# Edge-weight phase: new schedule for the per-tile logit, cell-index and value steps on VectorE within the select loop

A Trainium2 kernel in raw Bass, reviewed for correctness before it was run.

## The reference

~~~python
import numpy as np
import jax
import jax.numpy as jnp
def _softmax(x, axis=-1):
    return jax.nn.softmax(x, axis=axis)
def _gelu(x):
    return jax.nn.gelu(x, approximate=True)
def _silu(x):
    return jax.nn.silu(x)
def _sigmoid(x):
    return jax.nn.sigmoid(x)
def _layernorm(x, axis=-1, eps=1e-05):
    m = jnp.mean(x, axis=axis, keepdims=True)
    v = jnp.var(x, axis=axis, keepdims=True)
    return (x - m) / jnp.sqrt(v + eps)
def _scatter_add(tgt, idx, src, axis=0):
    return tgt.at[idx].add(src)
def _segment_sum(src, seg, n):
    return jax.ops.segment_sum(src, seg, n)
kernel_name = 'mk_gnn_preln_d2_gnn_r16_c100aa'
def setup_inputs(seed: int=0):
    np.random.seed(seed)
    _w = jnp.asarray
    def _rec_inputs():
        import jax
        import jax.numpy as jnp
        _gk = jax.random.key(seed)
        x = -0.000202 + 1 * jax.random.normal(jax.random.fold_in(_gk, 1), (6250, 128), jnp.float32)
        src = jax.random.randint(jax.random.fold_in(_gk, 2), (200000,), 0, 6250, jnp.int32)
        dst = jax.random.randint(jax.random.fold_in(_gk, 3), (200000,), 0, 6250, jnp.int32)
        _o = jnp.argsort(dst, stable=True)
        src = src[_o]
        dst = dst[_o]
        return (x, src, dst)
    x, src, dst = _rec_inputs()
    def _L0_gnn_setup():
        import jax, jax.numpy as jnp
        import numpy as np
        N_NODES = 3125
        N_EDGES = 50000
        D_IN = 128
        D_OUT = 128
        key = jax.random.key(seed)
        ks = jax.random.split(key, 6)
        x = jax.random.normal(ks[0], (N_NODES, D_IN), dtype=jnp.float32)
        edge_index = jax.random.randint(ks[1], (2, N_EDGES), 0, N_NODES, dtype=jnp.int32)
        s1 = 1.0 / np.sqrt(2 * D_IN)
        s2 = 1.0 / np.sqrt(D_IN)
        W1 = jax.random.normal(ks[2], (2 * D_IN, D_IN), dtype=jnp.float32) * s1
        b1 = jnp.zeros((D_IN,), dtype=jnp.float32)
        W2 = jax.random.normal(ks[3], (D_IN, 1), dtype=jnp.float32) * s2
        b2 = jnp.zeros((1,), dtype=jnp.float32)
        Wl = jax.random.normal(ks[4], (D_IN, D_OUT), dtype=jnp.float32) * s2
        bl = jnp.zeros((D_OUT,), dtype=jnp.float32)
        return {'x': x, 'edge_index': edge_index, 'W1': W1, 'b1': b1, 'W2': W2, 'b2': b2, 'Wl': Wl, 'bl': bl}
    _L0_gnn_all = _L0_gnn_setup()
    _L0_gnn_in = {k: v for k, v in _L0_gnn_all.items() if k in ('W1', 'b1', 'W2', 'b2', 'Wl', 'bl')}
    del _L0_gnn_all
    def _L1_gnn_setup():
        import jax, jax.numpy as jnp
        import numpy as np
        N_NODES = 3125
        N_EDGES = 37500
        D_IN = 128
        D_HID = 128
        NUM_LAYERS = 4
        def _graph_conv(x, src, dst, W, b, R, num_nodes):
            agg = jax.ops.segment_max(x[src], dst, num_segments=num_nodes)
            agg = jnp.where(jnp.isneginf(agg), 0.0, agg)
            return agg @ W + b + x @ R
        key = jax.random.key(seed)
        ks = jax.random.split(key, 8)
        x = jax.random.normal(ks[0], (N_NODES, D_IN), dtype=jnp.float32)
        edge_index = jax.random.randint(ks[1], (2, N_EDGES), 0, N_NODES, dtype=jnp.int32)
        s = 0.05
        W1 = jax.random.normal(ks[2], (D_IN, D_HID), dtype=jnp.float32) * s
        b1 = jnp.zeros((D_HID,), dtype=jnp.float32)
        R1 = jax.random.normal(ks[3], (D_IN, D_HID), dtype=jnp.float32) * s
        W2 = jax.random.normal(ks[4], (D_HID, D_HID), dtype=jnp.float32) * s
        b2 = jnp.zeros((D_HID,), dtype=jnp.float32)
        R2 = jax.random.normal(ks[5], (D_HID, D_HID), dtype=jnp.float32) * s
        return {'x': x, 'edge_index': edge_index, 'W1': W1, 'b1': b1, 'R1': R1, 'W2': W2, 'b2': b2, 'R2': R2}
    _L1_gnn_all = _L1_gnn_setup()
    _L1_gnn_in = {k: v for k, v in _L1_gnn_all.items() if k in ('W1', 'b1', 'R1', 'W2', 'b2', 'R2')}
    del _L1_gnn_all
    return {'x': x, 'src': src, 'dst': dst, 'L0_gnn_W1': _L0_gnn_in['W1'], 'L0_gnn_b1': _L0_gnn_in['b1'], 'L0_gnn_W2': _L0_gnn_in['W2'], 'L0_gnn_b2': _L0_gnn_in['b2'], 'L0_gnn_Wl': _L0_gnn_in['Wl'], 'L0_gnn_bl': _L0_gnn_in['bl'], 'L1_gnn_W1': _L1_gnn_in['W1'], 'L1_gnn_b1': _L1_gnn_in['b1'], 'L1_gnn_R1': _L1_gnn_in['R1'], 'L1_gnn_W2': _L1_gnn_in['W2'], 'L1_gnn_b2': _L1_gnn_in['b2'], 'L1_gnn_R2': _L1_gnn_in['R2']}
def reference(x, src, dst, L0_gnn_W1, L0_gnn_b1, L0_gnn_W2, L0_gnn_b2, L0_gnn_Wl, L0_gnn_bl, L1_gnn_W1, L1_gnn_b1, L1_gnn_R1, L1_gnn_W2, L1_gnn_b2, L1_gnn_R2):
    import jax
    import jax.numpy as jnp
    def _L0_gnn_ref(x, edge_index, W1, b1, W2, b2, Wl, bl):
        import jax, jax.numpy as jnp
        import numpy as np
        N_NODES = 3125
        N_EDGES = 50000
        D_IN = 128
        D_OUT = 128
        row, col = (edge_index[0], edge_index[1])
        n, d = x.shape
        xc = x[row]
        xn = x[col]
        h = jax.nn.relu(xc @ W1[:d] + xn @ W1[d:] + b1)
        mask = jax.nn.sigmoid(h @ W2 + b2)[:, 0]
        seg_sum = jax.ops.segment_sum(mask, row, num_segments=n)
        w = mask / (seg_sum[row] + 1e-09)
        agg = jax.ops.segment_sum(w[:, None] * xn, row, num_segments=n)
        deg = jax.ops.segment_sum(jnp.ones_like(mask), row, num_segments=n)
        out_emb = jnp.where((deg > 0)[:, None], 0.5 * x + 0.5 * agg, x)
        return jax.nn.relu(out_emb @ Wl + bl)
    def _L1_gnn_ref(x, edge_index, W1, b1, R1, W2, b2, R2):
        import jax, jax.numpy as jnp
        import numpy as np
        N_NODES = 3125
        N_EDGES = 37500
        D_IN = 128
        D_HID = 128
        NUM_LAYERS = 4
        def _graph_conv(x, src, dst, W, b, R, num_nodes):
            agg = jax.ops.segment_max(x[src], dst, num_segments=num_nodes)
            agg = jnp.where(jnp.isneginf(agg), 0.0, agg)
            return agg @ W + b + x @ R
        src, dst = (edge_index[0], edge_index[1])
        n = x.shape[0]
        h = jax.nn.relu(_graph_conv(x, src, dst, W1, b1, R1, n))
        for _ in range(NUM_LAYERS - 1):
            h = jax.nn.relu(_graph_conv(h, src, dst, W2, b2, R2, n))
        return h
    edge_index = jnp.stack([src, dst])
    h = jnp.maximum(_layernorm(x, axis=-1), 0.0)
    x = x + _L0_gnn_ref(h, edge_index, L0_gnn_W1, L0_gnn_b1, L0_gnn_W2, L0_gnn_b2, L0_gnn_Wl, L0_gnn_bl)
    h = jnp.maximum(_layernorm(x, axis=-1), 0.0)
    x = x + _L1_gnn_ref(h, edge_index, L1_gnn_W1, L1_gnn_b1, L1_gnn_R1, L1_gnn_W2, L1_gnn_b2, L1_gnn_R2)
    return x
_drawn_inputs = setup_inputs
def setup_inputs(seed=0):
    import zlib
    import numpy as np
    out = dict(_drawn_inputs(seed))
    spreads = {'L0_gnn_b1': (0.0, 0.8),
     'L0_gnn_bl': (0.0, 0.1),
     'L1_gnn_b1': (0.0, 0.571),
     'L1_gnn_b2': (0.0, 0.1)}
    factors = {'L0_gnn_W1': 8.0, 'L0_gnn_W2': 8.0}
    for name, (base, spread) in spreads.items():
        noise = np.random.default_rng([zlib.crc32(name.encode()), seed]).standard_normal(out[name].shape)
        drawn = base * np.exp(spread * noise) if base else spread * noise
        out[name] = jnp.asarray(drawn.astype(out[name].dtype))
    for name, factor in factors.items():
        out[name] = (out[name] * factor).astype(out[name].dtype)
    return out
~~~

## The kernel before

This version passed the check below.

Parts that the change does not touch are left out, as marked.

~~~python
import numpy as np
from contextlib import ExitStack
import concourse.bass as bass
from concourse import mybir
from concourse.alu_op_type import AluOpType as ALU
F32 = mybir.dt.float32
BF16 = mybir.dt.bfloat16
I32 = mybir.dt.int32
U8 = mybir.dt.uint8
I16 = mybir.dt.int16
F8 = mybir.dt.float8e4
ACT = mybir.ActivationFunctionType
AX = mybir.AxisListType
P = 128
NODES = 6250
EDGES = 200000
D = 128
TILES = -(-NODES // P)
NODES_PAD = TILES * P
LAST_ROWS = NODES - (TILES - 1) * P
PAD_NODE = NODES_PAD - 1
SUB = 8
CHUNKS = 2 * SUB * -(-EDGES // (P * 2 * SUB))
EDGES_PAD = P * CHUNKS
SUBS = CHUNKS // SUB
FULL_PARTS = EDGES // CHUNKS
REST = EDGES - FULL_PARTS * CHUNKS
assert FULL_PARTS == P - 1 and REST > 0 and PAD_NODE >= NODES
GROUP = 4
BLOCK = 64
NEAR = 32
LTILES = TILES + 1
SLOTS_MAX = EDGES + GROUP + EDGES // P + (GROUP + 1) * TILES + 2 * BLOCK
ZERO_ROW = NODES_PAD
TABLE_ROWS = NODES_PAD + P
BUCKETS = P
HEAD, TAIL = 4, 3
PASS = HEAD + TAIL
PASSES = TILES // PASS
assert PASSES * PASS == TILES
INFO = 4
PICK_AT = INFO + NEAR
OWN_B_AT = PICK_AT + TILES
OWN_H_AT = OWN_B_AT + D
RECORD = OWN_H_AT + D
NO_CODE = (1 << 13) - 1
assert NO_CODE // P > TILES
PITCH_BITS = 13
PITCH = 1 << PITCH_BITS
assert PITCH > ZERO_ROW + BLOCK
SPARE_GROUP = SLOTS_MAX // GROUP + 1
SLOT_GROUPS = SPARE_GROUP + BLOCK // GROUP
NEAR_ROUNDS = NEAR // 8
PICK_ROUNDS = -(-TILES // 8)
CLEARS, EARLY_CLEARS, CLEARS_AHEAD = 4 * TILES, 80, 4
BANK = 512
RANGES = 7
RANGE = TILES // RANGES
RCOLS = RANGE * P
assert RANGE * RANGES == TILES and BANK < RCOLS <= 2 * BANK and RANGE == PASS
CAP_BY_RANK = ((25, 16, 15, 14) + (13,) * 2 + (12,) * 3 + (11,) * 4 + (10,) * 5 + (9,) * 6 + (8,) * 6 + (7,) * 5
# ... lines 62 to 65 left out
CAP = tuple(CAP_BY_RANK[rank_of_place(u)] for u in range(TILES))
CAP_ALL = sum(CAP)
FIRST = tuple(sum(CAP[0:u]) for u in range(TILES))
TINY = 1e-30
# ... lines 70 to 85 left out
def gnn(nc, x_in, src_in, dst_in, w1_in, b1_in, w2_in, b2_in, wl_in, bl_in,
        gw1_in, gb1_in, gr1_in, gw2_in, gb2_in, gr2_in, out):
    def dram(name, shape, dt=F32):
        return nc.dram_tensor(name, shape, dt).ap()
# ... lines 90 to 104 left out
    with ExitStack() as whole:
        def tensors(ctx, tag=""):
            def sb(name, shape, dt=F32):
                return ctx.enter_context(nc.sbuf_tensor(name + tag, shape, dt))
            def ps(name, shape, dt=F32):
                return ctx.enter_context(nc.psum_tensor(name + tag, shape, dt))
            def sem(name):
                return ctx.enter_context(nc.semaphore(name + tag))
# ... lines 113 to 146 left out
        G_OFF, N_BLOCKS, B_OFF, QUICK_OFF, BODIES, SLOW = (
# ... lines 148 to 298 left out
        HALVES = ((0, 0, HEAD), (1, HEAD, TAIL))
# ... lines 300 to 311 left out
        with nc.cleanup_on_exit(), ExitStack() as ctx:
# ... lines 313 to 438 left out
            def _(dve):
# ... lines 440 to 451 left out
                own.wait()
                own.did(dve.tensor_reduce(most[:, :], degree[:, :], AX.X, ALU.max))
                dve.wait_ge(x_loaded, 32)
                for t in range(TILES):
# ... lines 456 to 489 left out
                def note_picks():
                    own.did(dve.tensor_scalar(lo_up[:, :, :], least[:, :, :], -1.0, float(P), ALU.mult, ALU.add))
                    own.wait()
                    own.did(dve.tensor_scalar(record[:, :, PICK_AT:OWN_B_AT].rearrange("p t s -> p s t"),
                                              lo_up[:, :, :], 0.0, None, ALU.max))
                    own.did(dve.tensor_scalar(is_picked[:, :, :], lo_up[:, :, :], 0.0, None, ALU.is_gt))
                    own.did(dve.tensor_tensor(lo_up[:, :, :], lo_up[:, :, :],
# ... lines 497 to 501 left out
                def drop_picks(t, r, but):
# ... lines 503 to 505 left out
                    listed.did(dve.match_replace(work[e][r % 2][:, :], picked[:, t, 8 * r:8 * r + 8],
                                                 work[e][1 - r % 2][:, :] if r else listed_up[:, t, :], 0.0))
                FIRST_WORK = (PICK_ROUNDS - 1) % 2
                def count_left(t, but):
# ... lines 510 to 513 left out
                def find(t, r, but):
                    listed.wait(but)
                    listed.did(dve.max(top[t % 2][:, 8 * r:8 * r + 8], work[t % 2][(FIRST_WORK + r) % 2][:, :]))
                def remove(t, r, but):
                    e, of = t % 2, (FIRST_WORK + r) % 2
# ... lines 519 to 521 left out
                def list_end(t, n, but):
                    e = t % 2
                    listed.wait(but)
                    if n == 0:
                        listed.did(dve.tensor_scalar(empty[e][:, :], top[e][:, :], 0.0, float(ZERO_ROW + 1),
                                                     ALU.is_equal, ALU.mult))
                    else:
                        listed.did(dve.scalar_tensor_tensor(record[:, t, INFO:INFO + NEAR], top[e][:, :],
                                                            -1.0, empty[e][:, :], ALU.add, ALU.add))
# ... lines 531 to 555 left out
                listed.wait()
                own.did(dve.tensor_reduce(most_load[:, :], load[:, :], AX.X, ALU.max))
                own.wait()
                own.did(dve.tensor_scalar(most_load[:, :], most_load[:, :], float(BLOCK - NEAR), None, ALU.add))
                own.wait()
                own.did(dve.tensor_tensor(most[:, :], most[:, :], most_load[:, :], ALU.max))
                own.wait()
                dve.sem_inc(most_made, 1)
                dve.wait_ge(most_spread, 1)
                own.did(dve.tensor_reduce(slow[:, :], all_most[:, :], AX.X, ALU.max))
                own.wait()
                own.did(dve.tensor_scalar(slow[:, :], slow[:, :], float(BLOCK), None, ALU.is_gt))
# ... lines 568 to 677 left out
        with ExitStack() as ctx:
# ... lines 679 to 739 left out
            def _(dve):
# ... lines 741 to 760 left out
                own.wait()
                own.did(dve.tensor_scalar(far, far, 0.0, None, ALU.max))
                own.wait()
                dve.sem_inc(deg_made, 1)
                dve.wait_ge(deg_turned, 1)
                own.did(dve.tensor_reduce(most[:, :], deg_t[:, :], AX.X, ALU.max))
                own.wait()
                ceil_div(slice(0, 1), GROUP)
                ceil_div(slice(1, 2), BLOCK)
                own.did(dve.tensor_copy(counts[:, 0:1], counts_i[:, 0:1]))
                own.did(dve.tensor_scalar(counts[:, 1:2], counts_i[:, 1:2], 1.0, None, ALU.max))
                own.wait()
                dve.sem_inc(counts_made, 1)
# ... lines 774 to 780 left out
                bodies = tile_info[:, BODIES:BODIES + 1]
                own.did(dve.tensor_scalar(bodies, bodies, 1.0, None, ALU.max))
                own.wait()
                own.did(dve.tensor_scalar(quick_f[:, :], quick_f[:, :], fast[0:1, :], None, ALU.mult))
# ... lines 785 to 794 left out
        BLOCKS_MAX = TILES + EDGES // BLOCK + 1
        with ExitStack() as ctx:
            sb, ps, sem = tensors(ctx)
            at = sb("l_at", [P, 1])
            left = sb("l_left", [P, 1])
            where = sb("l_where", [P, 1], I32)
# ... lines 801 to 818 left out
            def _(dve):
                def body(t, blocks, before):
                    base = t * 2 + before * 6 + 1
                    dve.wait_ge(v_did, base)
                    dve.tensor_copy(at[:, :], row_info[:, bass.ds(t, 1), 0]).then_inc(v_did, 1)
                    dve.tensor_copy(left[:, :], row_info[:, bass.ds(t, 1), 1]).then_inc(v_did, 1)
                    with dve.Fori(0, blocks) as b:
                        n = before + b
                        done = base + b * 6 + 2
                        dve.wait_ge(v_did, done)
                        dve.tensor_scalar(where[:, :], at[:, :], float(EDGES_PAD - BLOCK), None,
                                          ALU.min).then_inc(v_did, 1)
                        dve.wait_ge(v_did, done + 1)
                        dve.sem_inc(where_made, 1)
                        dve.tensor_scalar(at[:, :], at[:, :], float(BLOCK), None, ALU.add).then_inc(v_did, 1)
                        dve.tensor_scalar(valid[:, :], iota_block[:, :], left[:, :], None,
                                          ALU.is_lt).then_inc(v_did, 1)
# ... lines 836 to 865 left out
            def _(sp):
                def body(t, blocks, before):
                    first = tile_value(sp, G_OFF, t, SLOTS_MAX // GROUP - BLOCK // GROUP)
                    with sp.Fori(0, blocks) as b:
                        n = before + b
                        sp.wait_ge(block_written, n * 32 + 1)
                        turn(sp, turns)
                        sp.wait_ge(block_laid, n + 2)
                        at_group = nc.s_assert_within(
                            first + b * (BLOCK // GROUP), 0, (SLOTS_MAX - BLOCK) // GROUP,
                            skip_runtime_bounds_check_because="SLOTS_MAX bounds all tiles' slots")
                        sp.dma_start(slots[:, bass.ds(at_group * GROUP, BLOCK)],
                                     laid[:, :]).then_inc(block_written, 16)
                        sp.dma_start(slot_tile[:, bass.ds(at_group, BLOCK // GROUP)],
                                     tile_ids[0:1, bass.ds(t, 1), :].squeeze(1)).then_inc(block_written, 16)
                with is_slow(sp):
                    sp.sem_inc(block_written, 1)
                    tile_loop(sp, body)
                    total = tile_value(sp, B_OFF, LTILES - 1, BLOCKS_MAX)
                    sp.wait_ge(block_written, total * 32 + 33)
                    turn(sp, turns)
        SELECTS = RANGES * TILES
        CHUNK = RANGE
        CHUNKS_OF = TILES // CHUNK
        AT_END = SELECTS
        def ring_places(tiles, ring, flows):
            places, recent, at = [], [], 0
            for n in range(tiles):
                size = CAP[n % TILES]
                if at + size > ring:
                    at = 0
                under = [m for m, first, end in recent if first < at + size and at < end]
                recent = [r for r in recent if not (r[1] < at + size and at < r[2])] + [(n, at, at + size)]
                places.append((at, max(under + [n - flows]) + 1))
                at += size
            return places
        def landed_counts(tiles, flows):
            sums, counts = [0] * flows, []
            for n in range(tiles):
                sums[n % flows] += 16 * CAP[n % TILES]
                counts.append(sums[n % flows])
            return counts
        def reduced_at(u, lag):
            n = -(-sum(CAP[0:u + 1]) * SELECTS // CAP_ALL) + lag
            return n if n < SELECTS - 1 else AT_END
        A_RING, A_FLOWS, A_LAG, A_BEHIND, A_PICKS = 38, 10, 5, 5, 6
        A_PLACES, A_LANDED = ring_places(TILES, A_RING, A_FLOWS), landed_counts(TILES, A_FLOWS)
        WEIGHED_AT = tuple(reduced_at(u, A_LAG) for u in range(TILES))
        VALUED_AT = tuple(at + 3 if at + 3 < SELECTS else AT_END for at in WEIGHED_AT)
        TURN_AT = (5, 10)
        COLS, A_HIDDEN = 4, 5
        WIDTH = P // COLS
        FOURS = TILES // COLS * COLS
        MASK_AT = ((1, 4, 6), (3, 7, 9))
        whole_mask = ExitStack()
        mask_r = whole_mask.enter_context(nc.sbuf_tensor("mask_r", [P, TILES, TILES], F32))
        with nc.cleanup_on_exit(), ExitStack() as ctx:
            sb, ps, _ = tensors(ctx)
            sem = nc.alloc_semaphore
            own_b = sb("a_own_b", [P, TILES + 1, D])
            minus_bt = sb("a_minus_bt", [P, NODES_PAD])
            source = [sb(f"a_source{e}", [P, CHUNK, D]) for e in range(2)]
            parts = sb("a_parts", [P, TILES, 3, D], BF16)
            pick_row = [sb(f"a_pick_row{e}", [P, RCOLS], BF16) for e in range(A_PICKS)]
            choice = [sb(f"a_choice{e}", [P, CHUNK, RCOLS], F8) for e in range(3)]
            hidden = [sb(f"a_hidden{e}", [P, RCOLS]) for e in range(A_HIDDEN)]
            mask_t = sb("a_mask_t", [P, RCOLS])
            ring = sb("a_ring", [P, A_RING, D])
            value = sb("a_value", [P, CAP_ALL])
            same = sb("a_same", [P, CAP_ALL + 1])
            inner = sb("a_inner", [P, CAP_ALL])
            run = sb("a_run", [P, CAP_ALL])
            to_node = sb("a_to_node", [P, CAP_ALL])
            spare = sb("a_spare", [P, CAP_ALL])
            cell = sb("a_cell", [P, CAP_ALL], I32)
            row_at = sb("a_row_at", [P, TILES], I32)
            far_rows = sb("a_far_rows", [P, GROUP, D])
            far_slots = sb("a_far_slots", [P, GROUP], I32)
            far_tile = sb("a_far_tile", [1, 1], I32)
            far_logit = sb("a_far_logit", [P, GROUP])
            far_value = sb("a_far_value", [P, GROUP])
            far_cell = sb("a_far_cell", [P, GROUP], I32)
            w2_col = sb("a_w2_col", [P, 2 * WIDTH - 1])
            minus_w2 = sb("a_minus_w2", [P, P])
            w2_row = sb("a_w2_row", [P, D])
            b2 = sb("a_b2", [P, 1])
            wide = [ps(f"a_wide{q}", [P, 2 * BANK]) for q in range(2)]
            logits = ps("a_logits", [P, 2 * BANK])
            turned = ps("a_turned", [P, HEAD, D])
            mask_turned = ps("a_mask_turned", [P, HEAD, P])
            w2_clear = sem("a_w2_clear")
            own_loaded = [sem(f"a_own_loaded{a}") for a in range(RANGES)]
            own_turned = sem("a_own_turned")
            bt_made = sem("a_bt_made")
            source_loaded = [sem(f"a_source_loaded{e}") for e in range(2)]
            rest_made = sem("a_rest_made")
            parts_made = sem("a_parts_made")
            pick_loaded = [sem(f"a_pick_loaded{e}") for e in range(A_PICKS)]
            choice_made = sem("a_choice_made")
            choice_stored = [sem(f"a_choice_stored{e}") for e in range(3)]
# ... lines 966 to 970 left out
            masks_copied = sem("a_masks_copied")
            landed = [sem(f"a_landed{f}") for f in range(A_FLOWS)]
            rows_did = sem("a_rows_did")
            cells_did = sem("a_cells_did")
# ... lines 975 to 1038 left out
            def _(pool):
                def gather_tile(u):
                    at, after = A_PLACES[u]
                    if after > 0:
                        pool.wait_ge(logit_made, after)
                    for j in range(CAP[u]):
                        pool.indirect_dma_start(ring[:, at + j, :], None, table_a,
                                                bass.IndirectOffsetOnAxis(near[:, u, j:j + 1], 0)
                                                ).then_inc(landed[u % A_FLOWS], 16)
                def store_tile(u):
                    pool.wait_ge(value_made, u + 1)
                    for j in range(FIRST[u], FIRST[u] + CAP[u]):
                        pool.indirect_dma_start(mask_cells, bass.IndirectOffsetOnAxis(cell[:, j:j + 1], 0),
                                                value[:, j:j + 1], None).then_inc(cells_stored, 16)
                for u in range(TILES + A_BEHIND):
                    if u < TILES:
                        gather_tile(u)
                    if u >= A_BEHIND:
                        store_tile(u - A_BEHIND)
                bodies = bodies_of(pool)
                pool.sem_inc(far_used, 1)
# ... lines 1060 to 1077 left out
            def _(act):
                def load_pick(n):
                    a, s, e = n // TILES, n % TILES, n % A_PICKS
                    if n >= A_PICKS:
                        act.wait_ge(choice_made, n - A_PICKS + 1)
                    act.dma_start(pick_row[e][:, :], bc(picks[s:s + 1, a * RCOLS:(a + 1) * RCOLS], [P, RCOLS])
                                  ).then_inc(pick_loaded[e], 16)
                def convert(c, m):
                    if m == 0:
                        act.wait_ge(source_loaded[c % 2], (c // 2 + 1) * 16)
                    else:
                        act.wait_ge(rest_made, 2 * c + m)
                    act.copy(parts[:, c * CHUNK:(c + 1) * CHUNK, m, :], source[c % 2][:, :, :]).then_inc(parts_made, 1)
# ... lines 1091 to 1100 left out
                def weigh_tile(u):
                    mine = slice(FIRST[u], FIRST[u] + CAP[u])
                    act.wait_ge(logit_made, u + 1)
                    act.activation(value[:, mine], value[:, mine], ACT.Sigmoid, bias=b2[:, :]
                                   ).then_inc(weight_made, 1)
                for n in range(A_PICKS):
                    load_pick(n)
                for half in HALVES:
# ... lines 1109 to 1111 left out
                act.wait_ge(w_loaded, (3 + 3) * 16)
                for n in range(SELECTS):
                    a, s = n // TILES, n % TILES
                    c, m = s // CHUNK + 1, s % CHUNK
                    if a == 0 and c < CHUNKS_OF and m in (0, 2, 4):
                        convert(c, m // 2)
                    if n + A_PICKS < SELECTS:
                        load_pick(n + A_PICKS)
                    if a < RANGES - 1 and s in TURN_AT:
                        negate_own(a + 1, *HALVES[TURN_AT.index(s)])
                    if a and s == 2:
                        make_masks(a - 1)
                    for u in range(TILES):
                        if n == WEIGHED_AT[u] + 1:
                            weigh_tile(u)
                for u in range(TILES):
                    if WEIGHED_AT[u] + 1 >= SELECTS:
                        weigh_tile(u)
                make_masks(RANGES - 1)
# ... lines 1131 to 1137 left out
            def _(pe):
# ... lines 1139 to 1187 left out
                pe.wait_ge(w2_clear, 2)
                for n in range(SELECTS):
                    a, s = n // TILES, n % TILES
                    select(n)
# ... lines 1192 to 1197 left out
                    if a < RANGES - 1 and s in TURN_AT:
                        turn_own(a + 1, *HALVES[TURN_AT.index(s)])
                    for half, at in zip(HALVES, MASK_AT):
                        if a and s == at[1]:
                            turn_masks(a - 1, *half)
                dot(RANGES - 1, FOURS, TILES - FOURS)
# ... lines 1204 to 1206 left out
            def _(dve):
# ... lines 1208 to 1213 left out
                def compare(n):
                    m, s = n // CHUNK, n % CHUNK
                    dve.wait_ge(pick_loaded[n % A_PICKS], (n // A_PICKS + 1) * 16)
                    if s == 0 and m >= 3:
                        dve.wait_ge(selected, CHUNK * (m - 2))
                        dve.wait_ge(choice_stored[m % 3], m // 3 * 16)
                    dve.tensor_scalar(choice[m % 3][:, s, :], pick_row[n % A_PICKS][:, :], one_up[:, :], None,
                                      ALU.is_equal, saturate=False).then_inc(choice_made, 1)
                def take(n):
# ... lines 1223 to 1228 left out
                    dve.tensor_tensor(hidden[n % A_HIDDEN][:, :], wide[n % 2][:, 0:RCOLS],
                                      minus_bt[:, a * RCOLS:(a + 1) * RCOLS], ALU.max).then_inc(taken, 1)
                def copy_masks(a, h, first, count):
                    u = a * RANGE + first
                    dve.wait_ge(masks_turned, 2 * a + h + 1)
                    by_four = mask_turned[:, 0:count, :].rearrange("p c (g r) -> p c r g", r=WIDTH)
                    for g in range(COLS):
                        dve.tensor_scalar(mask_r[:, u:u + count, 0:FOURS].rearrange("p c (r g) -> p c r g", g=COLS)[:, :, :, g],
                                          by_four[:, :, 0:FOURS // COLS, g], TINY, None, ALU.max)
                    dve.tensor_scalar(mask_r[:, u:u + count, FOURS:TILES], mask_turned[:, 0:count, FOURS // COLS:FOURS // COLS + 1],
                                      TINY, None, ALU.max).then_inc(masks_copied, 1)
                def find_cells():
                    cells.did(dve.memset(inner[:, :], 1.0))
# ... lines 1242 to 1261 left out
                    cells.did(dve.tensor_tensor(to_node[:, :], to_node[:, :], spare[:, :], ALU.subtract))
                    cells.wait()
                    cells.did(dve.scalar_tensor_tensor(to_node[:, :], to_node[:, :], fast[:, :], inner[:, :], ALU.mult,
                                                       ALU.mult))
                    cells.wait()
                    cells.did(dve.tensor_tensor(cell[:, :], to_node[:, :], spare[:, :], ALU.add))
                    cells.wait()
                    for u in range(TILES):
                        mine = slice(FIRST[u], FIRST[u] + CAP[u])
                        cells.did(dve.tensor_tensor(cell[:, mine], cell[:, mine],
                                                    bc(row_at[:, u:u + 1], [P, CAP[u]]), ALU.bitwise_or))
                    cells.wait()
                def weigh_tile(u):
                    at, size = A_PLACES[u][0], CAP[u]
                    full, mine = [P, size, D], ring[:, at:at + size, :]
                    dve.wait_ge(landed[u % A_FLOWS], A_LANDED[u])
                    if u % RANGE == 0:
                        dve.wait_ge(own_loaded[u // RANGE], 16)
                    rows.did(dve.tensor_tensor(mine, mine, bc(own_b[:, u:u + 1, :], full), ALU.add))
                    rows.wait()
                    rows.did(dve.scalar_tensor_tensor(mine, mine, 0.0, bc(w2_row[:, :].unsqueeze(1), full),
                                                      ALU.max, ALU.mult))
                    rows.wait()
                    dve.tensor_reduce(value[:, FIRST[u]:FIRST[u] + size], mine, AX.X, ALU.add).then_inc(logit_made, 1)
                def value_tile(u):
                    mine = slice(FIRST[u], FIRST[u] + CAP[u])
                    dve.wait_ge(weight_made, u + 1)
                    dve.scalar_tensor_tensor(value[:, mine], value[:, mine], TINY, run[:, mine], ALU.max, ALU.mult
                                             ).then_inc(value_made, 1)
                dve.memset(w2_col[:, :], 0.0).then_inc(w2_clear, 1)
                split(0, 0)
                for n in range(3):
                    compare(n)
                split(0, 1)
                dve.wait_ge(w_loaded, (3 + 3) * 16)
                dve.tensor_scalar(minus_w2[:, :], bc(w2_col[:, WIDTH - 1:WIDTH], [P, P]), -1.0, None, ALU.mult
                                  ).then_inc(w2_clear, 1)
                for n in range(SELECTS):
                    a, s = n // TILES, n % TILES
                    if n + 3 < SELECTS:
                        compare(n + 3)
                    take(n)
                    c = s // CHUNK + 1
                    if a == 0 and c < CHUNKS_OF and s % CHUNK in (0, 2):
                        split(c, s % CHUNK // 2)
                    if n == CHUNK:
                        find_cells()
                    for half, at in zip(HALVES, MASK_AT):
                        if a and s == at[2]:
                            copy_masks(a - 1, *half)
                    for u in range(TILES):
                        if n == WEIGHED_AT[u]:
                            weigh_tile(u)
                        if n == VALUED_AT[u]:
                            value_tile(u)
                for u in range(TILES):
                    if WEIGHED_AT[u] == AT_END:
                        weigh_tile(u)
                for u in range(TILES):
                    if VALUED_AT[u] == AT_END:
                        value_tile(u)
                for half in HALVES:
                    copy_masks(RANGES - 1, *half)
                bodies = bodies_of(dve)
                dve.sem_inc(far_did, 1)
                with dve.Fori(0, bodies) as j:
                    did = j * 4 + 1
                    dve.wait_ge(far_loaded, j * 32 + 32)
                    turn(dve, turns)
                    tile = dve.value_load(far_tile[0:1, 0:1], min_val=0, max_val=TILES - 1)
                    for e in range(2):
                        dve.wait_ge(far_gathered[e], j * 32 + 32)
                    dve.wait_ge(far_did, did)
                    full = [P, GROUP, D]
                    dve.tensor_tensor(far_rows[:, :, :], far_rows[:, :, :], bc(own_b[:, bass.ds(tile, 1), :], full),
                                      ALU.add).then_inc(far_did, 1)
                    dve.tensor_tensor(far_cell[:, :], far_slots[:, :],
                                      bc(row_at[:, bass.ds(tile, 1)], [P, GROUP]), ALU.bitwise_or
                                      ).then_inc(far_did, 1)
                    dve.wait_ge(far_did, did + 2)
                    turn(dve, turns)
                    dve.scalar_tensor_tensor(far_rows[:, :, :], far_rows[:, :, :], 0.0,
                                             bc(w2_row[:, :].unsqueeze(1), full), ALU.max, ALU.mult
                                             ).then_inc(far_did, 1)
                    dve.wait_ge(far_did, did + 3)
                    turn(dve, turns)
                    dve.tensor_reduce(far_logit[:, :], far_rows[:, :, :], AX.X, ALU.add).then_inc(far_did, 1)
                    dve.wait_ge(far_did, did + 4)
                    dve.sem_inc(far_logits_made, 1)
                    dve.wait_ge(far_weighed, j + 1)
                    turn(dve, turns)
                    dve.tensor_scalar(far_value[:, :], far_value[:, :], TINY, None, ALU.max).then_inc(far_valued, 1)
        BLOCKS = SELECTS
        M_RING = 8
        SCALED = 6
        AHEAD = 4
        FIN_AT = (3, 5, 8, 14)
        ROWS_AT = 24
        ROWS_STORED = 16 * RANGE
        PILED = tuple(u for u in range(TILES) if u % 3 != 2)
        STRAIGHT = tuple(u for u in range(TILES) if u not in PILED)
        def piled_by(k):
            return k // TILES * len(PILED) + sum(u <= k % TILES for u in PILED)
        with ExitStack() as ctx:
# ... lines 1366 to 1418 left out
            def _(sp):
                sp.dma_start(wl[:, :], wl_in).then_inc(w_loaded, 16)
                sp.dma_start(bl[:, :], bl_in.rearrange("(o n) -> o n", o=1)).then_inc(w_loaded, 16)
                def load_fin(cb):
# ... lines 1423 to 1427 left out
                    if cb < RANGES - 1:
                        sp.dma_start(x[e][:, :, :], x_in[cb * RCOLS:(cb + 1) * RCOLS, :].rearrange(
                            "(t p) f -> p t f", p=P)).then_inc(fin_loaded[e], 16)
                    else:
                        sp.wait_ge(x_clear, 1)
                        first = cb * RCOLS
# ... lines 1434 to 1533 left out
            def _(dve):
# ... lines 1535 to 1551 left out
                def heap(k):
                    cb, u, e = k // TILES, k % TILES, k % M_RING
                    dve.wait_ge(mass_loaded[e], (k // M_RING + 1) * 16)
                    if u == PILED[0]:
                        if cb >= 2:
                            dve.wait_ge(totals_made, cb - 1)
                        dve.tensor_copy(pile[cb % 2][:, :], flat[e][:, :]).then_inc(piled, 1)
                    else:
                        dve.wait_ge(piled, piled_by(k) - 1)
                        dve.tensor_tensor(pile[cb % 2][:, :], pile[cb % 2][:, :], flat[e][:, :], ALU.add
                                          ).then_inc(piled, 1)
                def embed(cb):
                    e = cb % 2
                    dve.wait_ge(totals_made, cb + 1)
                    dve.wait_ge(multiplied, (cb + 1) * TILES)
                    dve.wait_ge(fin_loaded[e], cb // 2 * 32 + (32 if cb < RANGES - 1 else 48))
                    if cb:
                        dve.wait_ge(product_made, cb)
# ... lines 1570 to 1581 left out
                def join(cb):
                    e = cb % 2
                    dve.wait_ge(product_made, cb + 1)
                    own.did(dve.scalar_tensor_tensor(x[e][:, :, :], product[e][:, 0:RANGE, :], 0.0, x[e][:, :, :],
                                                     ALU.max, ALU.add))
                    own.wait()
                    dve.sem_inc(joined, 1)
# ... lines 1589 to 1626 left out
        LAYERS = 4
        RING = 56
        FLOWS = 10
        LAG = 5
        STEP = 4
        OWN_AT = (TILES - 10, TILES - 6)
        FAR_TILES = 4
        FAR_AT = TILES + 3
        PLACES, LANDED = ring_places(LAYERS * TILES, RING, FLOWS), landed_counts(LAYERS * TILES, FLOWS)
        REDUCED_AT = tuple(reduced_at(u, LAG) for u in range(TILES))
        def halved_sizes(size):
            sizes = []
            while size > 1:
                sizes.append(size)
                size -= size // 2
            return tuple(sizes)
        HALVED = tuple(halved_sizes(CAP[u]) for u in range(TILES))
        def halved_at():
            places, end = [], 0
            for u in range(TILES):
                first = REDUCED_AT[u]
                mine = [first + step for step in range(len(HALVED[u]))]
                mine[-1] = max(mine[-1], end)
                end = mine[-1]
                places.append(tuple(n if n < SELECTS - 1 else AT_END for n in mine))
            return tuple(places)
        HALVED_AT = halved_at()
        STAGED_AT = tuple(HALVED_AT[a * RANGE + RANGE - 1][-1] for a in range(RANGES))
        assert all(at + 4 * STEP < (a + 1) * TILES + OWN_AT[0] for a, at in enumerate(STAGED_AT[0:RANGES - 1]))
        assert REDUCED_AT[FAR_TILES - 1] <= FAR_AT < STAGED_AT[0]
        assert sum(CAP[0:FAR_TILES]) <= RING and REDUCED_AT[RANGES * RANGE - TAIL - 1] <= AT_END
        assert all(at + 5 * STEP < SELECTS for at in STAGED_AT[0:RANGES - 1]) and STAGED_AT[RANGES - 1] == AT_END
        with ExitStack() as ctx:
            sb, ps, sem = tensors(ctx)
# ... lines 1661 to 1722 left out
            def _(sp):
# ... lines 1724 to 1747 left out
                def load_own(layer, a):
                    no, first = (a, D) if layer == 0 else (RANGES + a, 0)
                    if layer == 0 and a >= 2:
                        sp.wait_ge(own_turned, 2 * (a - 1))
# ... lines 1752 to 1779 left out
            def _(pool):
                def node_of(u):
                    return bass.IndirectOffsetOnAxis(row_info[:, u, 2:3], 0)
                def gather_tile(layer, u):
                    n = layer * TILES + u
                    at, after = PLACES[n]
                    if after > 0:
                        pool.wait_ge(reduced, after)
                    for j in range(CAP[u]):
                        pool.indirect_dma_start(ring[:, at + j, :], None, table1[layer % 2],
                                                bass.IndirectOffsetOnAxis(near[:, u, j:j + 1], 0)
                                                ).then_inc(landed[n % FLOWS], 16)
# ... lines 1792 to 1879 left out
            def _(pe):
# ... lines 1881 to 1930 left out
                def turn_back(layer, a, h, first, count):
                    no = range_no(layer, a)
                    u = a * RANGE + first
                    pe.wait_ge(h_made, 2 * no + h + 1)
                    pe.wait_ge(best_made, 2 * no + (h + 1 if a == RANGES - 1 else 2))
                    if h:
                        pe.wait_ge(new_made, 2 * no + 1)
# ... lines 1938 to 1962 left out
            def _(dve):
# ... lines 1964 to 1968 left out
                def take(layer, n):
# ... lines 1970 to 1976 left out
                    else:
                        dve.wait_ge(taken, no - 1)
                        dve.tensor_tensor(side[:, :], side[:, :], found, ALU.max).then_inc(taken, 1)
                def merge(layer, a):
                    no = range_no(layer, a)
                    dve.wait_ge(taken, (no + 1) * TILES)
                    if no:
                        dve.wait_ge(product_made, 2 * no)
                    dve.tensor_tensor(best_t[:, :], even[:, :], odd[:, :], ALU.max).then_inc(merged, 1)
                halves = Count(dve, halved)
                last_half = {}
# ... lines 1988 to 2005 left out
                def join_far(layer, a, h, first, count):
# ... lines 2007 to 2009 left out
                    dve.tensor_tensor(staged[no % 2][:, tiles, :], staged[no % 2][:, tiles, :],
                                      far[:, u:u + count, :], ALU.max).then_inc(staged_made, 1)
                def join_turned(layer, a, h, first, count):
                    no = range_no(layer, a)
# ... lines 2014 to 2028 left out
                def find_far(layer):
                    did = bodies * (3 * layer) + (layer + 1)
                    with dve.Fori(0, bodies) as j:
# ... lines 2032 to 2037 left out
                        dve.tensor_tensor(pairs[:, :, :], far_rows[:, 0:2, :], far_rows[:, 2:4, :],
                                          ALU.max).then_inc(far_did, 1)
                        dve.wait_ge(far_did, did + j * 3 + 1)
                        dve.sem_inc(far_used, 1)
                        dve.tensor_tensor(best[:, :], pairs[:, 0, :], pairs[:, 1, :], ALU.max).then_inc(far_did, 1)
                        dve.wait_ge(far_did, did + j * 3 + 2)
                        dve.tensor_tensor(far[:, bass.ds(tile, 1), :].squeeze(1), far[:, bass.ds(tile, 1), :].squeeze(1),
                                          best[:, :], ALU.max).then_inc(far_did, 1)
                    dve.wait_ge(far_did, did + bodies * 3)
                    turn(dve, turns)
# ... lines 2048 to 2098 left out
_INS = ["x", "src", "dst", "L0_gnn_W1", "L0_gnn_b1", "L0_gnn_W2", "L0_gnn_b2", "L0_gnn_Wl", "L0_gnn_bl",
        "L1_gnn_W1", "L1_gnn_b1", "L1_gnn_R1", "L1_gnn_W2", "L1_gnn_b2", "L1_gnn_R2"]
def kernel(**inputs):
# ... lines 2102 to 2105 left out
    for name in _INS:
        a = np.ascontiguousarray(inputs[name])
        arrays[f"in_{name}"] = a
        args.append(nc.dram_tensor(f"in_{name}", a.shape, mybir.dt.from_np(a.dtype), kind="ExternalInput").ap())
    args.append(nc.dram_tensor("out_x", (NODES, D), F32, kind="ExternalOutput").ap())
# ... lines 2111 to 2113 left out
~~~

## The change

The attention phase gathers near-neighbour rows tile by tile and reduces them to logits between the 343 select steps. The change moves each tile's reduction 21 steps earlier, from a lag of 5 to an advance of 16, with a floor of `A_FIRST + u`, so no tile is left for after the loop. The cell-index computation moves from step 7 to just after the second tile's reduction, so that gather slots are freed sooner. The value step keeps its distance of three steps but never comes before the cell indices.

~~~diff
--- before.py
+++ after.py
@@ -907,12 +907,14 @@
             return counts
         def reduced_at(u, lag):
             n = -(-sum(CAP[0:u + 1]) * SELECTS // CAP_ALL) + lag
             return n if n < SELECTS - 1 else AT_END
-        A_RING, A_FLOWS, A_LAG, A_BEHIND, A_PICKS = 38, 10, 5, 5, 6
+        A_RING, A_FLOWS, A_EARLY, A_BEHIND, A_PICKS = 38, 10, 16, 5, 6
         A_PLACES, A_LANDED = ring_places(TILES, A_RING, A_FLOWS), landed_counts(TILES, A_FLOWS)
-        WEIGHED_AT = tuple(reduced_at(u, A_LAG) for u in range(TILES))
-        VALUED_AT = tuple(at + 3 if at + 3 < SELECTS else AT_END for at in WEIGHED_AT)
+        A_FIRST = 4
+        WEIGHED_AT = tuple(max(reduced_at(u, -A_EARLY), A_FIRST + u) for u in range(TILES))
+        CELLS_AT = WEIGHED_AT[1] + 1
+        VALUED_AT = tuple(max(at + 3, CELLS_AT) if at + 3 < SELECTS else AT_END for at in WEIGHED_AT)
         TURN_AT = (5, 10)
         COLS, A_HIDDEN = 4, 5
         WIDTH = P // COLS
         FOURS = TILES // COLS * COLS
@@ -1303,9 +1305,9 @@
                     take(n)
                     c = s // CHUNK + 1
                     if a == 0 and c < CHUNKS_OF and s % CHUNK in (0, 2):
                         split(c, s % CHUNK // 2)
-                    if n == CHUNK:
+                    if n == CELLS_AT:
                         find_cells()
                     for half, at in zip(HALVES, MASK_AT):
                         if a and s == at[2]:
                             copy_masks(a - 1, *half)
~~~

## The check

The check is the build for the chip, then a run in the instruction-level simulator with its race detector on. The run must end, and the outputs must be finite and agree with the reference within bounds. The ways it can end:

A. it passes
B. a data race: two accesses to the same memory (SBUF, PSUM or DRAM) that nothing orders, a PSUM bank conflict among them
C. a semaphore race: a wait that different increments can meet, or an increment or clear that is not ordered with a wait and can change what the wait sees
D. deadlock or hang: instructions wait on each other for ever, whether the build finds the cycle, the simulator stops, or the run times out
E. NaN or inf turns up in an output or on the way
F. wrong values: finite, but they differ from the reference by more than the check allows
G. a read of memory that was never written or still holds another tile's data, or an access out of bounds
H. the build refuses the kernel: no space, an operand or instruction that the hardware rules do not allow, or a check of the builder such as low-precision accumulation
I. the chip stops the program with an error

## The review, before the run

**Derived sizes.** TILES = 49, SELECTS = 343, CHUNK = RANGE = 7. `reduced_at(48, -16)` is 343 - 16 = 327, and its value step is 330. No entry becomes `AT_END`, so the three tail loops are empty. ACT's `n == WEIGHED_AT[u] + 1` reaches at most 328. Each tile is still weighed, activated and valued exactly once. Any negative result for an early tile would be lifted by `A_FIRST + u`.

**Pool against VectorE (highest deadlock risk).** Pool issues gather(u), then store(u-5). Gather(u) therefore sits behind store(u-6), which waits for `value_made` >= u-5. VectorE must issue `value_tile(u-6)` before `weigh_tile(u)`, so `VALUED_AT[u-6] <= WEIGHED_AT[u]` is needed. Equality is fine because the loop visits u-6 first.
- The ordinary case needs six tiles to span three steps. Both arms of the `max` give that unless caps are tiny. The visible caps are 7 or more for 35 of the 49 ranks.
- The new clamp matters for tile 0: `VALUED_AT[0]` is at least `WEIGHED_AT[1] + 1`. `WEIGHED_AT[6]` is at least 10, and five tiles separate it from tile 1. The clamp therefore falls before weigh(6).

**Ring reuse.** Gather(u) waits for `logit_made` >= `after`, and `after` <= u, so it only needs earlier weighs. `logit_made` comes from the `tensor_reduce` that last reads the slots. Tiles u and u+10 share a `landed` semaphore, but gather(u+10) waits for logit u+1 first. Full counts in `A_LANDED` are therefore unambiguous, which the Trainium skill's "DMA: Bandwidth & Descriptors" requires of a semaphore shared between transfers.

**ACT in the chain.** `value_tile(u)` at step W+3 or later waits for ACT's sigmoid at W+1.
- ACT reaches W+1 after `load_pick(W+7)`, which needs `choice_made` >= W+2. VectorE has compared through W+6 by then.
- `convert` needs splits from steps no later than W+1.
- `negate_own` and `make_masks` depend on PE work that VectorE has already fed.
- The offsets +1 and +3 are the old ones, and a shift of 21 keeps the phase within a chunk of 7 for unclamped tiles.

**Cell indices.** `find_cells()` precedes the tile loop within step `CELLS_AT`, and every value step is at `CELLS_AT` or later. It ends in `cells.wait()`, so `run` and `cell` are complete before any `value_made` increment. Pool reads `cell` only after `value_made`. No visible code reads `run`, `cell` or `row_at` earlier.

**Place deserving least trust.** `find_cells` used to run before any weigh; now tiles 0 and 1 are weighed first. If its unseen lines used `value` as scratch, logits would be overwritten, or race with ACT's in-place sigmoid. The visible lines use `inner`, `to_node`, `spare`, `cell`, `fast` and `row_at`. `spare` is the fallback cell index rather than a general scratch, but `same`, `run` and `to_node` already have their own storage. Nothing points to `value`.

**Earlier operands.**
- `w2_row` and `b2` are covered by `wait_ge(w_loaded, (3 + 3) * 16)` before the loop on both engines.
- `own_b` is covered by `own_loaded[u // RANGE]` at each range start. PE turns the same range at step 49(a-1)+5. `WEIGHED_AT[7]` is at least 11, against PE's step 5. With roughly balanced caps, later ranges lie near 49a - 9, against 49a - 44.
- Pool starts its gathers without a wait, as before. The stall at step 4 on `landed[0]` costs only time.

**Scatter into `mask_cells`.** Stores now begin sooner. Pool has no wait on the clears in either version, so the clears must be ordered before this phase. Residual doubt remains because the clearing code is not shown.

**Other checks.** Shapes, dtypes, PSUM banks and arithmetic are unchanged. `A_LAG` has no visible remaining use. `REDUCED_AT` in the later phase still uses `LAG`. Values are computed with the same operations on the same operands, so the numerics cannot move.

Chances: A 87%, B 4%, C 1%, D 4%, E 0.5%, F 2%, G 0.5%, H 0.5%, I 0.5%.

Forecast: A

## The result

The version passed the check. It also gave the right result on a Trainium2 chip.

## An earlier try

An earlier version of this change read memory that it had not written, or went out of bounds:

~~~text
RuntimeError: Attempt to read data for sbuf tensor a_run (id: 139) accessed memory that's potentially conflicting with
  - f_node_a0 (line 108, 
~~~

From that version to this one:

~~~diff
--- before.py
+++ after.py
@@ -904,21 +904,22 @@
             for n in range(tiles):
                 sums[n % flows] += 16 * CAP[n % TILES]
                 counts.append(sums[n % flows])
             return counts
         def reduced_at(u, lag):
             n = -(-sum(CAP[0:u + 1]) * SELECTS // CAP_ALL) + lag
             return n if n < SELECTS - 1 else AT_END
         A_RING, A_FLOWS, A_EARLY, A_BEHIND, A_PICKS = 38, 10, 16, 5, 6
         A_PLACES, A_LANDED = ring_places(TILES, A_RING, A_FLOWS), landed_counts(TILES, A_FLOWS)
-        A_FIRST, CELLS_AT = 4, 2
+        A_FIRST = 4
         WEIGHED_AT = tuple(max(reduced_at(u, -A_EARLY), A_FIRST + u) for u in range(TILES))
-        VALUED_AT = tuple(at + 3 if at + 3 < SELECTS else AT_END for at in WEIGHED_AT)
+        CELLS_AT = WEIGHED_AT[1] + 1
+        VALUED_AT = tuple(max(at + 3, CELLS_AT) if at + 3 < SELECTS else AT_END for at in WEIGHED_AT)
         TURN_AT = (5, 10)
         COLS, A_HIDDEN = 4, 5
         WIDTH = P // COLS
         FOURS = TILES // COLS * COLS
         MASK_AT = ((1, 4, 6), (3, 7, 9))
         whole_mask = ExitStack()
         mask_r = whole_mask.enter_context(nc.sbuf_tensor("mask_r", [P, TILES, TILES], F32))
         with nc.cleanup_on_exit(), ExitStack() as ctx:
             sb, ps, _ = tensors(ctx)
@@ -1299,19 +1300,19 @@
                                   ).then_inc(w2_clear, 1)
                 for n in range(SELECTS):
                     a, s = n // TILES, n % TILES
                     if n + 3 < SELECTS:
                         compare(n + 3)
                     take(n)
                     c = s // CHUNK + 1
                     if a == 0 and c < CHUNKS_OF and s % CHUNK in (0, 2):
                         split(c, s % CHUNK // 2)
-                    if n == WEIGHED_AT[CELLS_AT]:
+                    if n == CELLS_AT:
                         find_cells()
                     for half, at in zip(HALVES, MASK_AT):
                         if a and s == at[2]:
                             copy_masks(a - 1, *half)
                     for u in range(TILES):
                         if n == WEIGHED_AT[u]:
                             weigh_tile(u)
                         if n == VALUED_AT[u]:
                             value_tile(u)
~~~

## Which parts matter

Each of these was run through the same check:

- the change without its part at lines 1307 to 1307 (from `if n == CHUNK:`) of the kernel before: passed the check

## Why

The riskiest place is VectorE's program order between `find_cells()` and the first `value_tile`. `value_tile` multiplies by `run[:, mine]`. No printed line writes `run`; its write must stand in the lines of `find_cells` that are left out, so reading it too early would find bytes not yet written in this phase.

The earlier try broke at this place. It ran `find_cells()` at `n == WEIGHED_AT[CELLS_AT]` with `CELLS_AT` 2, so at tile 2's weigh step. It valued each tile at `at + 3`, with nothing tying the two schedules together. The simulator stopped on a read of `a_run`, whose bytes could still belong to `f_node_a0`.

That happens when tile 2's weigh step lies more than three steps after that of tile 0 or tile 1. The floor `A_FIRST + u` alone would give steps 4, 5 and 6 and a first value at 7, which is safe. So the proportional arm of the `max` must have pushed tile 2 further out. The caps of the first tiles are not printed, so the exact step is not known. The message names the buffer but not the reading instruction; `value_tile` as the reader is an inference.

In the passing version, `CELLS_AT = WEIGHED_AT[1] + 1`, and `VALUED_AT` uses `max(at + 3, CELLS_AT)`. From tile 1 on, `at + 3` is already later than `CELLS_AT`, so the clamp can bind only for tile 0. Where the two steps are equal, `if n == CELLS_AT:` stands before the `for u in range(TILES)` loop, so `find_cells` still comes first. It ends in `cells.wait()`. In the printed code Pool reads `cell` only after `pool.wait_ge(value_made, u + 1)`, so it is ordered through the same step.

The run without the moved line kept `if n == CHUNK:` and passed. The arithmetic agrees. `WEIGHED_AT[0]` is at least 4, so no value step comes before 7, and at step 7 `find_cells` still precedes the tile loop. The new position is therefore not needed for correctness. What matters is that no value step precedes whichever position is chosen.

Next is the loop between Pool and VectorE. In Pool's code `store_tile(u - 6)` stands before `gather_tile(u)` and waits for that tile's value. On VectorE `weigh_tile(u)` waits for that gather through `landed`. So `value_tile(u - 6)` must come before `weigh_tile(u)`.
- On the floor arm the six tiles span six steps against a distance of three.
- On the proportional arm the caps of six tiles must span at least three; not all caps are printed, but the runs did not deadlock, so they do.
- Where tile 0's clamp binds, its value comes one step after tile 1's weigh, which is before tile 6's.

A value distance larger than the span of six tiles would have closed the cycle (not run).

ACT weighs at `WEIGHED_AT[u] + 1`, and VectorE waits for `weight_made` at step +3 or later, as before. The last tile is weighed at 343 - 16 = 327 and valued at 330, so nothing is left at `AT_END` and nothing is done twice.

Ring slots stay safe because `gather_tile` waits on `logit_made`, which the last reader of the slots raises. Each `landed` semaphore serves tiles ten apart, and the later gather waits for the earlier logit. Its full counts are therefore unambiguous, as the Trainium skill's "DMA: Bandwidth & Descriptors" asks.

The evidence leaves some things to the runs alone. The wait that orders the mask clears before the earlier scatters is not printed, nor is most of `find_cells`, which now runs after two tiles have been weighed. The passes show no conflict there for this input and these caps only.

## On a chip

The simulator runs under its own timing; on silicon, engines and DMA completions keep other times, and the Trainium skill's "VectorE: DVE Perf Modes" says that the DRAIN after each op does not make a same-engine read after write safe, while a semaphore removes the stale read. Here the visible code supplies such waits (`cells.wait()`, `rows.wait()`), and the version also gave the right result on a Trainium2 chip.

## The review in hindsight

The forecast was right. The step that decided it was "`find_cells()` precedes the tile loop within step `CELLS_AT`, and every value step is at `CELLS_AT` or later." This is the relation that the earlier try lacked. The review closed it from the `max(at + 3, CELLS_AT)` line and from the position of `if n == CELLS_AT:` above the tile loop, and it saw that the clamp matters for tile 0.

The inequality `VALUED_AT[u-6] <= WEIGHED_AT[u]` was also the right test for the Pool and VectorE cycle.

The label of least trust went elsewhere, to `value` possibly serving as scratch in the lines of `find_cells` that are left out. That doubt was fair, and the passes found nothing there. The order against the first value step was the more fragile point, but the review had already checked it.

## What to carry to other kernels

When a schedule is moved earlier, list every one-time producer inside the loop and check its step against the earliest consumer's step, with the real sizes. Two schedules computed from different tiles can cross even when a lower floor makes them look safe; state the relation as a `max` or an assert. When both fall on the same step, check which stands first in the loop body, and that a wait on the producer's completion stands before the consumer.
